# Transformer block: self-attention, two cross-attentions and a feed-forward layer

A Trainium2 kernel in raw Bass, and a series of changes to it. Each change is traced through the code, then its result is given.

Three attentions `A0`, `A1` and `A2` run in turn, and `PLAN` and the `UNDER_` lists hold the projections, normalisations and feed-forward products that go before, under and after them. Every engine walks the same lists: the tensor engine computes scores, transposes and products, the scalar engine takes exponentials and splits results into parts, the vector engine takes the row maxima and reads out outputs, Pool fills `Vst` and pads stacks, and the sync queue stores parts to DRAM and loads them back as stacks. Products listed between attentions use four PSUM banks in `ring`, and side work uses `SM`; a product may write a ring bank only after `READ` of the product four places earlier. Split results go through `SB` = 4 buffers, freed by `parts_stored` or `REST`. Counting semaphores such as `mm_ready`, `st_done`, `stack_in`, `pad_ready` and `vst_ready` order the engines.

## The inputs

The reference program's inputs, by name, type and shape:

~~~text
x: float32 [2, 1024, 256]
ctx_1024: float32 [2, 77, 256]
L0_xattn_Wq: float32 [256, 256]
L0_xattn_bq: float32 [256]
L0_xattn_Wk: float32 [256, 256]
L0_xattn_bk: float32 [256]
L0_xattn_Wv: float32 [256, 256]
L0_xattn_bv: float32 [256]
L1_xattn_sa_in_w: float32 [768, 256]
L1_xattn_sa_in_b: float32 [768]
L1_xattn_sa_out_w: float32 [256, 256]
L1_xattn_sa_out_b: float32 [256]
L1_xattn_ln1_g: float32 [256]
L1_xattn_ln1_b: float32 [256]
L1_xattn_cq_w: float32 [256, 256]
L1_xattn_cq_b: float32 [256]
L1_xattn_ck_w: float32 [256, 256]
L1_xattn_ck_b: float32 [256]
L1_xattn_cv_w: float32 [256, 256]
L1_xattn_cv_b: float32 [256]
L1_xattn_co_w: float32 [256, 256]
L1_xattn_co_b: float32 [256]
L1_xattn_ln2_g: float32 [256]
L1_xattn_ln2_b: float32 [256]
L1_xattn_w1: float32 [1024, 256]
L1_xattn_b1: float32 [1024]
L1_xattn_w2: float32 [256, 1024]
L1_xattn_b2: float32 [256]
L1_xattn_ln3_g: float32 [256]
L1_xattn_ln3_b: float32 [256]
~~~

## The kernel

This version passes the check below. Parts that the changes do not touch are left out, as marked.

~~~python
import itertools
import numpy as np
import concourse.bass as bass
from concourse import mybir
from contextlib import ExitStack
FP32 = mybir.dt.float32
BF16 = mybir.dt.bfloat16
F32R = mybir.dt.float32r
ALU = mybir.AluOpType
ACT = mybir.ActivationFunctionType
AX = mybir.AxisListType
BATCH, SEQ, DIM = 2, 1024, 256
HEADS = 16
HD = DIM // HEADS
CTX = 77
TOK = BATCH * SEQ
FF = 1024
EPS = 1e-5
SCALE = HD ** -0.5
P = 128
KC = DIM // P
NT = TOK // P
BLK = 512
NB = TOK // BLK
TPB = BLK // P
QUAD = 4
NG = BATCH * HEADS // QUAD
HALVES = SEQ // BLK
NQ = NG * HALVES
PARTS = 3
BANDS = [(0, 0), (0, 1), (0, 2), (1, 0), (1, 1), (2, 0)]
SROWS = len(BANDS) * HD
MROWS = SROWS + PARTS
PAIR = QUAD // 2
NHEAD = P // HD
HALF = P // 2
HPARTS = 2
K_BANDS, Q_BANDS = (0, 0, 1), (0, 1, 0)
HROWS = len(K_BANDS) * HD
HMROWS = HROWS + HPARTS
TWO_ONES = float(np.array([0x3F803F80], np.uint32).view(np.float32)[0])
SB = 4
C_BQ0, C_BK0, C_SAQ, C_SAK, C_CQ, C_CK, C_G1, C_B1, C_G2, C_B2, C_G3, C_B3, C_F1 = range(0, 26, 2)
B_V0, B_VS, B_SO, B_CV, B_CO, B_F2 = range(6)
PER = {"proj_q0": 2, "proj_k0": 2, "proj_kc": 2, "vals_c": 4, "t_ln1": 2, "proj_q1": 2,
       "proj_k1": 2, "vals_s": 4, "t_a1": 2, "out_1": 4, "t_ln2": 2, "proj_q2": 2,
       "t_a2": 2, "out_2": 4, "t_ln3": 2, "up": 8, "down": 4}
def block_of(stage, tb, first=0, count=None):
    return [(stage, tb, i) for i in range(first, first + (count or PER[stage]))]
def chunks(i, *stages, tb):
    return [(stage, tb, i) for stage in stages]
def one_in_two(first, work):
    return {first + 2 * n: [w] for n, w in enumerate(work)}
UNDER_A0 = {
    **{n: [("load", n), ("pads", "a1", n)] for n in range(NB)},
    8: [("load", 4), ("load", 5)],
    9: [("x1", 0)],
    10: [("norm", 0, 0), ("x1", 1), ("load", 6), ("load", 7)],
    11: [("norm", 0, 1)] + block_of("t_ln1", 0),
    12: block_of("proj_q1", 0) + block_of("t_ln1", 1),
    13: block_of("proj_k1", 0),
    14: block_of("proj_q1", 1),
    15: block_of("proj_k1", 1),
}
UNDER_A1 = {
    **one_in_two(67, block_of("t_a1", 0) + block_of("out_1", 0) + [("stats", 1, 0)]
                 + block_of("t_a1", 1) + [("norm", 1, 0)] + block_of("out_1", 1) + [("stats", 1, 1)]
                 + block_of("t_ln2", 0) + [("norm", 1, 1)] + chunks(0, "proj_q2", tb=0) + block_of("t_ln2", 1)
                 + chunks(0, "proj_q2", tb=1) + chunks(1, "proj_q2", tb=0) + chunks(1, "proj_q2", tb=1)),
    98: [("pads", "a2", 0), ("keys", "a2")],
    112: [("pads", "a2", 1)],
    114: [("values", "a2", 0)],
    115: [("stack", "a2", 0)],
    118: [("stack", "a2", 1)],
    119: [("max", "a2", 0), ("max", "a2", 1)],
    120: [("max", "a2", 2), ("max", "a2", 3)],
# ... lines 77 to 99 left out
CHORES = ("x1", "stats", "norm", "load", "keys", "stack", "pads", "values")
class Attention:
    def __init__(self, index, key_tiles, keys, lead, rows_ahead, rows_at, buffers, banks, under, split_by, lag):
        self.name = f"a{index}"
        self.kt = key_tiles
# ... lines 105 to 121 left out
    def units_of(self, t):
        n = self.units // self.kt
        return range(self.lead + t * n, min(self.lead + (t + 1) * n, NQ * self.units))
    def side(self, t):
        q, kt = divmod(t, self.kt)
        n = self.units // self.kt
        work = [((i + 1) * QUAD // n - 1, ("max", self.name, u)) for i, u in enumerate(self.units_of(t))]
        if kt == self.rows_at and q + self.rows_ahead < NQ:
            work.append((2, ("rows", self.name, q + self.rows_ahead)))
        if t >= 2 and (t - 2) % self.kt == self.kt - 1 and (t - 2) // self.kt < NQ:
            work.append((3, ("out", self.name, (t - 2) // self.kt)))
        more = [w for w in self.under.get(t, []) if w[0] not in CHORES]
        work += [(min(i, QUAD - 1) if len(more) > 1 else 2, w) for i, w in enumerate(more)]
        return sorted(work, key=lambda w: w[0])
# ... lines 136 to 142 left out
    def products(self, t):
        return [w for w in self.under.get(t, []) if w[0] in PER]
    def chores(self, t):
        return [w for w in self.under.get(t, []) if w[0] in CHORES]
# ... lines 147 to 154 left out
ATT = {att.name: att for att in (A0, A1, A2)}
AFTER_GROUP = {("a1", 1): (A0, 7), ("a1", 2): (A0, 7), ("a2", "keys"): (A1, 5),
               ("a2", 0): (A1, 5), ("a2", 1): (A1, 6), ("a2", 2): (A1, 6), ("a2", 3): (A1, 7)}
BEFORE_A0 = [("proj_k0", 0), ("proj_q0", 0), ("keys", "a0"), ("proj_q0", 1), ("stack", "a0", 0), ("vals_c", 0),
             ("values", "a0", 0), ("stack", "a0", 1), ("proj_q0", 2), ("stack", "a0", 2), ("proj_q0", 3),
             ("side", A0, 0, len(A0.before)), ("stack", "a0", 3)]
BEFORE_A1 = [("stack", "a1", 0), ("vals_s", 0), ("x1", 2), ("vals_s", 1), ("x1", 3),
             ("norm", 0, 2), ("side", A1, 0, 2), ("t_ln1", 2),
             ("norm", 0, 3), ("side", A1, 2, 4), ("t_ln1", 3), ("pads", "a1", NB)]
SPREAD = [(stage, tb, i, 1) for stage, tb in (("proj_q1", 2), ("proj_k1", 2), ("proj_q1", 3), ("proj_k1", 3))
          for i in range(KC)]
BEFORE_A1 += [w for i, chunk in enumerate(SPREAD) for w in (("side", A1, 2 * i + 4, 2 * i + 6), chunk)]
BEFORE_A1 += [("values", "a1", 0), ("proj_kc", 0), ("side", A1, 2 * len(SPREAD) + 4, len(A1.before)), ("stack", "a1", 1),
              ("vals_s", 2), ("vals_s", 3), ("stack", "a1", 2)]
BEFORE_A2 = []
AFTER_A2 = [("t_a2", 2), ("t_a2", 3), ("up", 0), ("out_2", 2), ("out_2", 3), ("norm", 2, 2), ("norm", 2, 3),
            ("up", 1), ("down", 0), ("t_ln3", 2), ("t_ln3", 3), ("up", 2), ("down", 1), ("up", 3),
            ("down", 2), ("down", 3)]
PLAN = [(BEFORE_A0, A0), (BEFORE_A1, A1), (BEFORE_A2, A2), (AFTER_A2, None)]
BOTH_DVE, BOTH_POOL = ("dve", "dve"), ("pool", "pool")
def ring_split_by(stage, tb):
    return BOTH_DVE if stage == "proj_k0" or stage == "proj_q0" and tb < 3 else BOTH_POOL
def last_half(tb):
    return (tb // HALVES) * (NQ // BATCH) + (QUAD - 1) * HALVES + tb % HALVES
def xattn_kernel(nc, xT_d, x_d, cT_d, ident_d, cols_d, rows_d, wq0, wk0, wv0, sa_w, so_w,
                 cqw, ckw, cvw, cow, w1, w2, out):
    q_parts = nc.dram_tensor("q_parts", [2, PARTS, BATCH * DIM, SEQ], BF16).ap()
    q_rows = nc.dram_tensor("q_rows", [BATCH * HEADS, HROWS, SEQ], FP32).ap()
    k_rows = nc.dram_tensor("k_rows", [BATCH * HEADS, HROWS, SEQ], FP32).ap()
    c_parts = nc.dram_tensor("c_parts", [2, PARTS, DIM, BATCH * CTX], BF16).ap()
    ctx = ExitStack()
    with ctx:
        def sb(name, shape, dt=FP32):
            return ctx.enter_context(nc.sbuf_tensor(name, shape, dt))
        def sem(name):
            return ctx.enter_context(nc.semaphore(name))
        fm = sb("fm", [P, KC, TOK])
        X = sb("X", [P, NT, DIM])
        A = sb("A", [P, NT, DIM])
        V = sb("V", [P, NG, SEQ // P, QUAD * HD])
# ... lines 195 to 204 left out
        Qst = [stacks[:, n, 1] for n in range(A1.buffers)]
        def short_stack(tile):
            return tile.bitcast(BF16).rearrange("p (h t) -> p h t", h=QUAD)
        Kb = [short_stack(tile.rearrange("p n t -> p (n t)")) for tile in Kst]
# ... lines 209 to 212 left out
        QST = {"a0": [Vb[0], Vb[1], Qb[2], Qb[1]], "a1": Qst, "a2": [Qb[2], Qb[0], Kb[0], Qb[1]]}
# ... lines 214 to 242 left out
        SM = ctx.enter_context(nc.psum_tensor("SM", [P, 4, BLK], FP32))
        ST = ctx.enter_context(nc.psum_tensor("ST", [P, 3, BLK], FP32))
        PV = ctx.enter_context(nc.psum_tensor("PV", [P, BLK], FP32))
        ring = [ST[:, 0, :], ST[:, 1, :], ST[:, 2, :], PV[:, :]]
        def side_bank(att, w):
            n = 4 // att.banks
            k = (PLACE[w] - SIDE_0[att.name]) % att.banks
            return SM[:, k * n:(k + 1) * n, :].rearrange("p n c -> p (n c)")
        def values_of(t):
            b, i = divmod(t, SEQ // P)
            return V[:, b * QUAD:(b + 1) * QUAD, i, :]
        in_k0 = sem("in_k0")
        in_ctx = sem("in_ctx")
        in_ident = sem("in_ident")
        in_xT = [sem(f"in_xT{n}") for n in range(NB)]
        in_x = sem("in_x")
        in_w = sem("in_w")
        in_cols = sem("in_cols")
        in_b = sem("in_b")
        in_ffn = sem("in_ffn")
        ident_ready = sem("ident_ready")
        bias_scaled = sem("bias_scaled")
        pool_step = sem("pool_step")
        pad_ready = sem("pad_ready")
# ... lines 267 to 305 left out
        BEFORE = {"a1": "a0", "a2": "a1"}
        LAST_CHUNK = {"a0": "proj_q0", "a1": "proj_k1", "a2": "proj_q2"}
        PADS = {"a1": [3, 4, 4], "a2": [5, 6, 6, 7]}
        QP = {"a0": q_parts[0], "a1": q_rows, "a2": q_parts[1]}
        KP = {"a0": c_parts[0], "a1": k_rows, "a2": c_parts[1]}
        VC = {"a0": Vc[:, 0], "a2": Vc[:, 1]}
        SPLITS = {
            "proj_q0": (w_q0, 0, C_BQ0, SCALE, "x", q_parts[0]),
            "proj_k0": (w_k0, 0, C_BK0, 1.0, "c", c_parts[0]),
            "proj_kc": (w_ck, 0, C_CK, 1.0, "c", c_parts[1]),
            "proj_q1": (w_sa, 0, C_SAQ, 1.0, "x", q_rows),
            "proj_k1": (w_sa, DIM, C_SAK, 1.0, "x", k_rows),
            "proj_q2": (w_cq, 0, C_CQ, SCALE, "x", q_parts[1]),
        }
        BANDED = {"proj_q1": Q_BANDS, "proj_k1": K_BANDS}
        GAINS = {"t_ln1": (C_G1, C_B1), "t_ln2": (C_G2, C_B2), "t_ln3": (C_G3, C_B3)}
        READER = {"vals_c": v_ready, "vals_s": v_ready, "out_1": x_added[1], "out_2": x_added[2], "down": x_added[3],
                  "up": hid_ready}
        READ, PLACE, CHUNK, REST, DONE, NTH, CHUNKS = {}, {}, {}, {}, {}, {}, []
        ring_order, counts, SIDE_0, RING_END = [], {}, {}, {}
        def enlist_chunk(w, engines):
# ... lines 327 to 364 left out
        def side_in_bank(w):
            return side_done, PLACE[w] + 1
        def input_of(w):
            stage, tb, _i = w
            if stage in GAINS:
                return norm_ready, (int(stage[-1]) - 1) * NT + (tb + 1) * TPB
            if stage in ("t_a1", "t_a2"):
                return READ["out", "a" + stage[-1], last_half(tb)]
            if stage == "proj_q0":
                return in_xT[tb], 32 if tb == 0 else 16
            if stage == "down":
                return hid_ready, (tb + 1) * (FF // P)
            before = {"proj_q1": "t_ln1", "proj_k1": "t_ln1", "vals_s": "t_ln1", "proj_q2": "t_ln2",
                      "out_1": "t_a1", "out_2": "t_a2", "up": "t_ln3"}
            if stage in before:
                return READ[before[stage], tb, KC - 1]
            return (in_k0, 16 * 2) if stage == "proj_k0" else (in_ctx, 16 * 3)
        def width_of(w):
            return BLK if SPLITS[w[0]][4] == "x" else BATCH * CTX
        def stored(eng, w):
            for k in range(SB):
                if CHUNK[w] >= k:
                    eng.wait_ge(*store_of(CHUNK[w] - (CHUNK[w] - k) % SB))
        def store_of(n):
            return parts_stored[n % SB], 16 * sum(len(BANDED.get(w[0], (0,))) for w in CHUNKS[n % SB:n + 1:SB])
        def buffer_free(eng, n):
            if n >= SB:
                eng.wait_ge(*(store_of(n - SB) if CHUNKS[n][0] in BANDED or CHUNKS[n - SB][0] in BANDED else REST[n - SB]))
        def rows_sent(att, q):
            before = {"a0": 0, "a1": 16 * NQ // 2, "a2": 16 * (1 + QUAD) * NQ // 2}[att.name]
            return rows_in[q % 2], before + 16 * (QUAD if att.whole else 1) * (q // 2 + 1)
        def short_of(att, q):
            return q if att is A0 else NQ + q
        block = ctx.enter_context(nc.Block())
        @block.sync
        def _(sp):
            def load(tile, src, done):
                sp.dma_start(tile, src.rearrange("(k p) n -> p k n", p=P)).then_inc(done, 16)
            load(ctxT[:, :, :], cT_d, in_k0)
            load(w_k0[:, :, :], wk0, in_k0)
# ... lines 405 to 414 left out
            def late_load(what):
                if what < NB:
                    tokens = slice(what * TPB, (what + 1) * TPB)
                    sp.dma_start(X[:, tokens, :], x_d.rearrange("(t p) d -> p t d", p=P)[:, tokens, :]) \
                      .then_inc(in_x, 16)
                else:
                    tile, src = ((w_sa, sa_w), (w_so, so_w), (w_cq, cqw), (w_co, cow))[what - NB]
                    load(tile[:, :, :], src, in_w)
            def store_parts(w):
                stage, tb, mc = w
                n, width = CHUNK[w], width_of(w)
                if stage in BANDED:
                    b, c = divmod(tb * BLK, SEQ)
                    dst = SPLITS[stage][5][b * HEADS + mc * NHEAD:b * HEADS + (mc + 1) * NHEAD, :, c:c + width]
                    sp.wait_ge(*READ[w])
                    for band, part in enumerate(BANDED[stage]):
                        sp.dma_start(dst[:, band * HD:(band + 1) * HD, :], parts32[:, n % SB, part, :].bitcast(FP32)) \
                          .then_inc(parts_stored[n % SB], 16)
                    return
                if width == BLK:
                    b, c = divmod(tb * BLK, SEQ)
                    dst = SPLITS[stage][5][:, b * DIM + mc * P:b * DIM + (mc + 1) * P, c:c + width]
                else:
                    dst = SPLITS[stage][5][:, mc * P:(mc + 1) * P, :]
                sp.wait_ge(*DONE[n])
                sp.dma_start(dst.rearrange("r p t -> p r t"), split[:, n % SB, :, 0:width]) \
                  .then_inc(parts_stored[n % SB], 16)
            def stack(att, g):
                n = g % att.buffers
                if g >= att.buffers:
                    sp.wait_ge(st_done, (att.t0 + (g - att.buffers + 1) * HALVES * att.kt) * QUAD)
                elif (att.name, g) in AFTER_GROUP:
                    old, last = AFTER_GROUP[att.name, g]
                    sp.wait_ge(st_done, (old.t0 + (last + 1) * HALVES * old.kt) * QUAD)
                if g % 2 == 0:
                    stored(sp, (LAST_CHUNK[att.name], 2 * (g // QUAD) + 1, g % QUAD // 2))
                if att.whole:
                    if g < att.buffers:
                        sp.wait_ge(pad_ready, PADS["a1"][g])
                    heads = slice(g * QUAD, (g + 1) * QUAD)
                    for side in range(2):
                        low = side * HALF
                        sp.dma_start(Qst[n][low + HROWS:low + HMROWS, :, :].rearrange("r n t -> r (n t)")
                                     .rearrange("r (c t) -> r c t", t=P).bitcast(FP32),
                                     zeros[:, :].unsqueeze(1).to_broadcast([HPARTS, PAIR * SEQ // P, P])) \
                          .then_inc(stack_in[att.name][n], 16)
                        sp.dma_start(Qst[n][low:low + HROWS, :, :].bitcast(FP32), q_rows[heads]
                                     .rearrange("(n s) r t -> s r n t", s=2)[side]).then_inc(stack_in[att.name][n], 16)
                        sp.dma_start(Kst[n][low:low + HROWS, :, :].bitcast(FP32), k_rows[heads]
                                     .rearrange("(n s) r t -> s r n t", s=2)[side]).then_inc(stack_in[att.name][n], 16)
                    return
                heads = slice(g * QUAD * HD, (g + 1) * QUAD * HD)
                for band, (_kpart, qpart) in enumerate(BANDS):
                    rows = slice(band * HD, (band + 1) * HD)
                    sp.dma_start(QST[att.name][n][rows, :, :],
                                 QP[att.name][qpart, heads, :].rearrange("(h d) t -> d h t", d=HD)) \
                      .then_inc(stack_in[att.name][n], 16)
            def chore(w):
                att = ATT[w[1]] if w[0] in ("keys", "stack") else None
                if w[0] == "keys":
                    if att is A0:
                        stored(sp, ("proj_k0", 0, 1))
                    else:
                        old, last = AFTER_GROUP["a2", "keys"]
                        sp.wait_ge(st_done, (old.t0 + (last + 1) * HALVES * old.kt) * QUAD)
                    for band, (kpart, _qpart) in enumerate(BANDS):
                        sp.dma_start(Kc[band * HD:(band + 1) * HD, :, :],
# ... lines 482 to 485 left out
                elif w[0] == "stack":
                    stack(att, w[2])
            def side(w):
                if w[0] == "rows":
                    att, q = ATT[w[1]], w[2]
                    g, j = divmod(q, HALVES)
                    if att is not A1 and j == 0 and g < att.buffers:
                        sp.wait_ge(pad_ready, 1 if att is A0 else PADS["a2"][g])
                    sp.wait_ge(*READ[w])
                    if att.whole:
                        for c in range(QUAD):
                            side, n = divmod(c, PAIR)
                            rows = slice(side * HALF + HROWS, side * HALF + HMROWS)
                            sp.dma_start(Qst[g % att.buffers][rows, n, j * BLK:(j + 1) * BLK].bitcast(FP32),
                                         mrow32[c * HPARTS * TPB:(c + 1) * HPARTS * TPB, q % 2, :].bitcast(FP32)) \
                              .then_inc(rows_in[q % 2], 16)
                        return
                    sp.dma_start(QST[att.name][g % att.buffers][SROWS:MROWS, :, j * BLK:(j + 1) * BLK],
                                 mrow[:, q % 2, :]).then_inc(rows_in[q % 2], 16)
            def between(stages):
                for stage, tb, *more in stages:
                    if stage == "side":
                        for w in tb.before[more[0]:more[1]]:
                            side(w)
                    elif stage in SPLITS:
                        for w in block_of(stage, tb, *more):
                            store_parts(w)
                    elif stage in CHORES:
                        chore((stage, tb, *more))
# ... lines 515 to 531 left out
            attention(A1)
            sp.wait_ge(vst_ready, A1.g0 + NG)
            load(w_1, w1, in_ffn)
            load(w_2, w2, in_ffn)
            between(BEFORE_A2)
            attention(A2)
            for t in range(NT):
                sp.wait_ge(x_added[3], t + 1)
                sp.dma_start(out[t * P:(t + 1) * P, :], X[:, t, :]).then_inc(out_done, 16)
            sp.wait_ge(out_done, 16 * NT)
        @block.tensor
        def _(pe):
            mm = nc.tensor.matmul
            BY_TOKEN = {"vals_s": (w_sa, 2 * DIM), "out_1": (w_so, 0), "out_2": (w_co, 0)}
            def product(w, ps):
                stage, tb, i = w
                if i == 0:
                    pe.wait_ge(*input_of(w))
                if w == ("proj_q1", 0, 0):
                    pe.wait_ge(in_w, 16 * 4)
                if stage in SPLITS:
                    weight, w0, *_r = SPLITS[stage]
                    width = width_of(w)
                    src, c0 = (fm, tb * BLK) if width == BLK else (ctxT, 0)
                    for k in range(KC):
                        last = mm(ps[:, 0:width], weight[:, k, w0 + i * P:w0 + (i + 1) * P],
# ... lines 558 to 587 left out
            def side(host, w):
                i, first = PLACE[w], SIDE_0[host.name]
                if i - first >= host.banks:
                    pe.wait_ge(side_read, i - host.banks + 1)
                elif first > 0:
                    pe.wait_ge(side_read, first)
                ps = side_bank(host, w)
                kind = w[0]
                att, which = (ATT[w[1]], w[2]) if kind in ("max", "rows", "out") else (None, None)
                if kind == "max":
                    q, v = divmod(which, att.units)
                    g, j = divmod(q, HALVES)
                    Q = QST[att.name][g % att.buffers]
                    if which == 0 and not att.whole:
                        pe.wait_ge(keys_in, 16 * len(BANDS) * (1 if att is A0 else 2))
                    if v == 0 and j == 0:
                        pe.wait_ge(stack_in[att.name][g % att.buffers],
                                   16 * (6 if att.whole else len(BANDS)) * (g // att.buffers + 1))
                    if att.whole:
                        tile, n, c = v // 4, v // 2 % 2, v % 2
                        c0 = j * BLK + tile * P
                        for s in range(2):
                            rows = slice(s * HALF, (s + 1) * HALF)
                            last = mm(ps[:, s * BLK:(s + 1) * BLK], Q[rows, n, c0:c0 + P],
# ... lines 612 to 617 left out
                elif kind == "rows":
                    if PLACE[w] < A0.lead + 2:
                        pe.wait_ge(ident_ready, 1)
                    pe.wait_ge(mp_ready, att.q0 + which + 1)
                    if att.whole:
                        last = nc.tensor.transpose(ps[0:TPB * HPARTS * QUAD, 0:P], mp32[:, which % 2, :].bitcast(FP32),
# ... lines 624 to 627 left out
                elif kind == "out":
                    pe.wait_ge(pv_out, att.q0 + which + 1)
                    for n in range(TPB):
                        last = nc.tensor.transpose(ps[:, n * P:(n + 1) * P],
# ... lines 632 to 635 left out
            def between(stages):
                for stage, tb, *more in stages:
                    if stage == "side":
                        for w in tb.before[more[0]:more[1]]:
                            side(tb, w)
                    elif stage in PER:
                        for w in block_of(stage, tb, *more):
                            r = PLACE[w]
                            if r >= len(ring):
                                pe.wait_ge(*READ[ring_order[r - len(ring)]])
                            product(w, ring[r % len(ring)]).then_inc(mm_ready, 1)
            def ring_empty(att):
# ... lines 648 to 702 left out
            attention(A2)
            pe.wait_ge(in_ffn, 32)
            between(AFTER_A2)
        @block.scalar
        def _(act):
            act_fn = nc.scalar.activation
            act.dma_start(cols[:, :], cols_d).then_inc(in_cols, 16)
            act.dma_start(ident[:, :], ident_d).then_inc(in_ident, 16)
            act.wait_ge(in_cols, 16)
            act.wait_ge(bias_scaled, 1)
            def first_part(w):
                n, width = CHUNK[w], width_of(w)
                act.wait_ge(*READ[w])
                if n >= SB:
                    act.wait_ge(*store_of(n - SB))
                act_fn(split[:, n % SB, 0, 0:width], q32[:, n % SB, 0:width], ACT.Copy).then_inc(part1_ready, 1)
            def high(w, ps):
                n = CHUNK[w]
                c = SPLITS[w[0]][2] + w[2]
                buffer_free(act, n)
                act_fn(parts32[:, n % SB, 0, :], ps[:, 0:BLK], ACT.Identity, bias=cols[:, c:c + 1]).then_inc(high_ready, 1)
            def second_part(w):
                n, width = CHUNK[w], width_of(w)
                act.wait_ge(*REST[n])
                act_fn(split[:, n % SB, 1, 0:width], r32[:, n % SB, 0:width], ACT.Copy).then_inc(part2_ready, 1)
            def between(stages):
                for stage, tb, *more in stages:
                    for w in block_of(stage, tb, *more) if stage in PER else []:
                        ps, i = ring[PLACE[w] % len(ring)], w[2]
                        if stage in BANDED:
                            act.wait_ge(mm_ready, PLACE[w] + 1)
                            high(w, ps)
                        elif stage in SPLITS:
                            n, width = CHUNK[w], width_of(w)
                            c = SPLITS[stage][2] + i
                            act.wait_ge(mm_ready, PLACE[w] + 1)
                            buffer_free(act, n)
                            act_fn(q32[:, n % SB, 0:width], ps[:, 0:width], ACT.Identity,
                                   bias=cols[:, c:c + 1], scale=SPLITS[stage][3]).then_inc(q32_ready, 1)
                            first_part(w)
                            if w == block_of(stage, tb, *more)[-1]:
                                for done in block_of(stage, tb, *more):
                                    second_part(done)
                        elif stage in ("t_a1", "t_a2"):
                            act.wait_ge(mm_ready, PLACE[w] + 1)
                            act_fn(fm[:, i, tb * BLK:(tb + 1) * BLK], ps, ACT.Copy).then_inc(fm_ready, 1)
                        elif stage in GAINS:
                            gain, bias = GAINS[stage]
                            act.wait_ge(mm_ready, PLACE[w] + 1)
                            act_fn(fm[:, i, tb * BLK:(tb + 1) * BLK], ps, ACT.Identity,
                                   bias=cols[:, bias + i:bias + i + 1],
                                   scale=cols[:, gain + i:gain + i + 1]).then_inc(fm_ready, 1)
                        elif stage == "up":
                            act.wait_ge(mm_ready, PLACE[w] + 1)
                            if i == 0 and tb >= 2:
                                act.wait_ge(mm_ready, PLACE["down", tb - 2, TPB - 1] + 1)
                            act_fn(hid[tb % 2][:, i, :], ps, ACT.Gelu, bias=cols[:, C_F1 + i:C_F1 + i + 1]) \
                                .then_inc(hid_ready, 1)
            def values_out(att, q):
                act.wait_ge(pv_done, att.t0 + (q + 1) * att.kt)
                if q >= 2:
                    act.wait_ge(*side_in_bank(("out", att.name, q - 2)))
                elif att is not A0:
                    act.wait_ge(*side_in_bank(("out", BEFORE[att.name], NQ + q - 2)))
                act_fn(pvT[:, q % 2, :], PV[:, :], ACT.Copy).then_inc(pv_out, 1)
            def attention(att):
                for t in range(att.last):
                    q = t // att.kt - 1 if t % att.kt == 0 and 1 <= t <= att.steps else None
                    if t < att.steps and att.t0 + t >= 2:
                        act.wait_ge(pv_done, att.t0 + t - 1)
                    for h in range(QUAD):
                        if t < att.steps:
                            n = (att.t0 + t) * QUAD + h
                            act.wait_ge(st_done, n + 1)
                            act_fn(prob[0:att.keys, t % 2, h, :], ST[0:att.keys, n % 3, :], ACT.Exp,
                                   scale=SCALE if att.whole else 1.0).then_inc(exp_done, 1)
                        if h == (3 if att.whole else 1) and q is not None:
                            values_out(att, q)
                        for slot, w in att.side(t):
                            if slot == h and w[0] in BANDED:
                                act.wait_ge(*side_in_bank(w))
                                high(w, side_bank(att, w))
                    for w in att.products(t - att.lag[0]):
                        if w[0] in SPLITS and w[0] not in BANDED:
                            first_part(w)
                    for w in att.products(t - att.lag[1]):
                        if w[0] in SPLITS and w[0] not in BANDED:
                            second_part(w)
            between(BEFORE_A0)
            act.wait_ge(pad_ready, 2)
            attention(A0)
            between(BEFORE_A1)
# ... lines 795 to 801 left out
            def groups_of(x):
                return x.rearrange("p (g c) -> p g c", g=QUAD)
# ... lines 804 to 862 left out
            def side(host, w):
                ps = side_bank(host, w)
                kind = w[0]
                att, which = (ATT[w[1]], w[2]) if kind in ("max", "rows", "out") else (None, None)
                if kind == "max":
                    q, v = divmod(which, att.units)
                    if v == 0 and att.q0 + q >= 2:
                        dve.wait_ge(mp_ready, att.q0 + q - 1)
                    dve.wait_ge(*side_in_bank(w))
                    if att.whole:
                        tile, n, c = v // 4, v // 2 % 2, v % 2
                        ins = vec.tensor_reduce(nm2[:, q % 2, c, tile, 2 * n:2 * n + 2],
                                                ps.rearrange("p (s k) -> p s k", s=2), AX.X, ALU.max, negate=True)
                    else:
                        ins = vec.tensor_reduce(nm[:, q % 2, v, :],
                                                ps[:, 0:QUAD * CTX].rearrange("p (h k) -> p h k", h=QUAD),
                                                AX.X, ALU.max, negate=True)
                elif kind == "rows":
                    if which >= 2:
                        dve.wait_ge(*rows_sent(att, which - 2))
                    elif att is not A0:
                        dve.wait_ge(*rows_sent(ATT[BEFORE[att.name]], NQ + which - 2))
                    dve.wait_ge(*side_in_bank(w))
                    ins = vec.tensor_copy(mrow32[:, which % 2, :], ps[0:TPB * HPARTS * QUAD, 0:P]) if att.whole else \
                        vec.tensor_copy(mrow[:, which % 2, :], ps.bitcast(BF16)[0:PARTS * QUAD, 0:BLK])
                elif kind == "out":
                    g, j = divmod(which, HALVES)
                    heads = ps[:, 0:BLK].rearrange("p (i h c) -> p i h c", i=TPB, h=QUAD)
                    dve.wait_ge(*side_in_bank(w))
                    vec.reciprocal(rden[:, which % 2], heads[:, :, :, HD:HD + 1].rearrange("p i h c -> p i (h c)")) \
                        .then_inc(rd_done, 1)
                    dve.wait_ge(rd_done, att.q0 + which + 1)
                    b, h0 = g // QUAD, (g % QUAD) * QUAD
                    t0 = b * (SEQ // P) + j * TPB
                    dst = A[:, t0:t0 + TPB, h0 * HD:(h0 + QUAD) * HD].rearrange("p i (h d) -> p i h d", h=QUAD)
                    ins = vec.tensor_tensor(dst, heads[:, :, :, 0:HD],
                                            rden[:, which % 2].unsqueeze(3).to_broadcast([P, TPB, QUAD, HD]),
                                            ALU.mult)
                else:
                    dve.wait_ge(*side_in_bank(w))
                    ins = read_out(w, ps)
                ins.then_inc(side_read, 1)
                if kind == "max" and att.whole and v == att.units - 1:
                    halves = [nm2[:, q % 2, c].rearrange("p i (n s) -> p s n i", s=2) for c in range(2)]
                    dve.wait_ge(*READ[w])
                    vec.tensor_tensor(na[:, q % 2].rearrange("p (s n) i -> p s n i", s=2), halves[0], halves[1],
                                      ALU.min).then_inc(max_ready, 1)
# ... lines 910 to 919 left out
            def between(stages):
                for stage, tb, *more in stages:
                    if stage == "side":
                        for w in tb.before[more[0]:more[1]]:
                            side(tb, w)
                    elif stage in CHORES:
                        chore((stage, tb, *more))
                    elif stage in BANDED:
                        for w in block_of(stage, tb, *more):
                            dve.wait_ge(mm_ready, PLACE[w] + 1)
                            read_out(w, ring[PLACE[w] % len(ring)]).then_inc(low_ready, 1)
                    elif stage in SPLITS:
                        if ring_split_by(stage, tb) == BOTH_DVE:
                            for w in block_of(stage, tb, *more):
                                rest(w)
                            for w in block_of(stage, tb, *more):
                                third_part(w)
                    elif stage in READER and stage != "up":
                        for w in block_of(stage, tb, *more):
                            dve.wait_ge(mm_ready, PLACE[w] + 1)
                            read_out(w, ring[PLACE[w] % len(ring)]).then_inc(READ[w][0], 1)
                        if stage in ("out_1", "out_2"):
                            statistics(int(stage[-1]), tb)
# ... lines 943 to 968 left out
        def _(pool):
            gp = nc.gpsimd
            steps = [0]
            used = [0]
            def step(ins):
                ins.then_inc(pool_step, 1)
                steps[0] += 1
                pool.wait_ge(pool_step, steps[0])
            def space():
                used[0] += 1
                return gp.memset(spacer[:, used[0]:used[0] + 1], 0.0)
            def pad(tile, first, value):
                step(gp.memset(tile[first:first + 32].bitcast(FP32), value))
            def padded():
                step(space())
                space().then_inc(pad_ready, 1)
                step(space())
            for tile in QST["a0"]:
# ... lines 987 to 989 left out
            padded()
            step(gp.memset(Vst[:, :, :, :, :], 0.0))
            step(gp.memset(Vst[:, :, :, :, HD:HD + 1], 1.0))
            step(gp.memset(prob[64:P, :, :, :], 0.0))
            step(gp.memset(nexp[:, :], -0.5))
            padded()
            def stationary(att, g):
                if g >= 2:
                    pool.wait_ge(pv_done, att.t0 + (g - 1) * HALVES * att.kt)
                elif att is not A0:
                    old = ATT[BEFORE[att.name]]
                    pool.wait_ge(pv_done, old.t0 + (NG - 1 + g) * HALVES * old.kt)
                    if att is A2:
                        step(space())
                        step(gp.memset(Vst[64:P, g % 2, 0, :, :], 0.0))
                        step(gp.memset(Vst[0:CTX, g % 2, 0, :, HD:HD + 1], 1.0))
                if att is A0 and g == 0:
                    pool.wait_ge(v_ready, PER["vals_c"])
                if att.whole:
                    if g % QUAD == 0:
                        pool.wait_ge(*READ["vals_s", 2 * (g // QUAD) + 1, TPB - 1])
                    gp.tensor_copy(Vst[:, g % 2, :, :, 0:HD], V[:, g].rearrange("p k (h d) -> p k h d", h=QUAD)) \
                        .then_inc(vst_ready, 1)
                else:
                    b, h0 = g // QUAD, (g % QUAD) * QUAD
                    src = VC[att.name][0:CTX, b, h0 * HD:(h0 + QUAD) * HD]
                    gp.tensor_copy(Vst[0:CTX, g % 2, 0, :, 0:HD], src.rearrange("p (h d) -> p h d", h=QUAD)) \
                        .then_inc(vst_ready, 1)
            def pads(att, part):
                step(space())
                if att is A1:
                    if part < 2:
                        pad(Kst[part], 32, 1.0)
                        pad(Kst[part], SROWS, 1.0)
                    elif part == 2:
                        pad(Qst[0], 32, 0.0)
                        pad(Qst[0], SROWS, 0.0)
                        padded()
                    elif part == NB:
                        pool.wait_ge(st_done, A0.steps * QUAD)
                        pad(Qst[1], 32, 0.0)
                        pad(Qst[2], 32, 0.0)
                        pad(Kst[2], 32, 1.0)
                        pad(Kst[2], SROWS, 1.0)
                        padded()
                    step(space())
                    return
                pool.wait_ge(st_done, (att.t0 - (2 - part) * HALVES * A1.kt) * QUAD)
                if part == 0:
                    pad(Kst[2], SROWS, TWO_ONES)
                    pad(Qst[2], SROWS, 0.0)
                elif part == 1:
                    pad(Qst[0], SROWS, 0.0)
                    pad(Kst[0], SROWS, 0.0)
                else:
                    pad(Qst[1], SROWS, 0.0)
                padded()
            def side(w):
                if w[0] != "max" or w[2] % ATT[w[1]].units != ATT[w[1]].units - 1:
                    return
                q = w[2] // ATT[w[1]].units
                n = ATT[w[1]].q0 + q
                pool.wait_ge(*READ[w])
                if q >= 2:
                    pool.wait_ge(*side_in_bank(("rows", w[1], q - 2)))
                elif w[1] in BEFORE:
                    pool.wait_ge(*side_in_bank(("rows", BEFORE[w[1]], NQ + q - 2)))
                if w[1] == "a1":
                    pool.wait_ge(max_ready, q + 1)
                    a, m = na[:, q % 2], mp32[:, q % 2].rearrange("p (c r i) -> p c r i", c=QUAD, r=HPARTS)
                    gp.tensor_copy(m[:, :, 0, :], a).then_inc(mp_high, 1)
                    pool.wait_ge(mp_high, q + 1)
                    gp.tensor_tensor(m[:, :, 1, :], a, m[:, :, 0, :].bitcast(FP32), ALU.subtract).then_inc(mp_ready, 1)
                    return
                n = short_of(ATT[w[1]], q)
                a, r, m = nm[:, q % 2], nr[:, q % 2], mp[:, q % 2]
                gp.tensor_copy(m[:, :, 0, :], a).then_inc(mp_p1, 1)
                pool.wait_ge(mp_p1, n + 1)
                gp.tensor_tensor(r, a, m[:, :, 0, :], ALU.subtract).then_inc(mp_r1, 1)
                pool.wait_ge(mp_r1, n + 1)
                gp.tensor_copy(m[:, :, 1, :], r).then_inc(mp_p2, 1)
                pool.wait_ge(mp_p2, n + 1)
                gp.tensor_tensor(m[:, :, 2, :], r, m[:, :, 1, :], ALU.subtract).then_inc(mp_ready, 1)
            def rsqrt(n, tb):
                pool.wait_ge(mv_ready, n * NT + (tb + 1) * TPB)
                a = rstd[:, tb * TPB:(tb + 1) * TPB]
                gp.tensor_scalar(a, mv[:, tb * TPB:(tb + 1) * TPB, 1], EPS, None, ALU.add).then_inc(var_ready, 1)
                pool.wait_ge(var_ready, n * NB + tb + 1)
                gp.tensor_tensor(a, a, nexp[:, 0:TPB], ALU.pow).then_inc(rstd_ready, 1)
            def add_bias(n, tb):
# ... lines 1080 to 1100 left out
            def between(stages):
                for stage, tb, *more in stages:
                    if stage == "side":
                        for w in tb.before[more[0]:more[1]]:
                            side(w)
                    elif stage in CHORES:
                        chore((stage, tb, *more))
                        if stage == "norm":
                            add_bias(tb, *more)
                    elif stage in ("out_1", "out_2"):
                        rsqrt(int(stage[-1]), tb)
                    elif stage in SPLITS and stage not in BANDED and ring_split_by(stage, tb) == BOTH_POOL:
                        for w in block_of(stage, tb, *more):
                            rest(w)
                        for w in block_of(stage, tb, *more):
                            third_part(w)
# ... lines 1117 to 1141 left out
def kernel(**inputs):
# ... lines 1143 to 1164 left out
    for name, a in arrays:
        a = _np.ascontiguousarray(a)
        feeds[f"in_{name}"] = a
        args.append(nc.dram_tensor(f"in_{name}", a.shape, _mybir.dt.from_np(a.dtype), kind="ExternalInput").ap())
    args.append(nc.dram_tensor("out_0", (TOK, DIM), _mybir.dt.float32, kind="ExternalOutput").ap())
# ... lines 1170 to 1173 left out
~~~

## The check

Each version is built for the chip and then run in the instruction-level simulator with its race detector on. The run must end, and the outputs must be finite and agree with the reference within bounds. A version can fail by a data race (a PSUM bank conflict among them), a semaphore race, a deadlock, NaN or inf, wrong values, a read of memory that it has not written, or a refusal by the build. The simulator fills memory that was never written with NaN and refuses most reads of bytes that still belong to an earlier tile.

## Change 1, to the kernel above

~~~diff
--- before.py
+++ after.py
@@ -164,8 +164,8 @@
 SPREAD = [(stage, tb, i, 1) for stage, tb in (("proj_q1", 2), ("proj_k1", 2), ("proj_q1", 3), ("proj_k1", 3))
           for i in range(KC)]
 BEFORE_A1 += [w for i, chunk in enumerate(SPREAD) for w in (("side", A1, 2 * i + 4, 2 * i + 6), chunk)]
-BEFORE_A1 += [("values", "a1", 0), ("proj_kc", 0), ("side", A1, 2 * len(SPREAD) + 4, len(A1.before)), ("stack", "a1", 1),
-              ("vals_s", 2), ("vals_s", 3), ("stack", "a1", 2)]
+BEFORE_A1 += [("values", "a1", 0), ("side", A1, 2 * len(SPREAD) + 4, len(A1.before)), ("stack", "a1", 1),
+              ("vals_s", 2), ("vals_s", 3), ("proj_kc", 0), ("stack", "a1", 2)]
 BEFORE_A2 = []
 AFTER_A2 = [("t_a2", 2), ("t_a2", 3), ("up", 0), ("out_2", 2), ("out_2", 3), ("norm", 2, 2), ("norm", 2, 3),
             ("up", 1), ("down", 0), ("t_ln3", 2), ("t_ln3", 3), ("up", 2), ("down", 1), ("up", 3),
@@ -1027,14 +1027,15 @@
                         padded()
                     elif part == NB:
                         pool.wait_ge(st_done, A0.steps * QUAD)
+                        step(space())
                         pad(Qst[1], 32, 0.0)
                         pad(Qst[2], 32, 0.0)
                         pad(Kst[2], 32, 1.0)
                         pad(Kst[2], SROWS, 1.0)
                         padded()
-                    step(space())
                     return
                 pool.wait_ge(st_done, (att.t0 - (2 - part) * HALVES * A1.kt) * QUAD)
+                step(space())
                 if part == 0:
                     pad(Kst[2], SROWS, TWO_ONES)
                     pad(Qst[2], SROWS, 0.0)
~~~

The change moves `("proj_kc", 0)` in `BEFORE_A1` behind the `vals_s` blocks, and in `pads` puts a `step(space())` after each `st_done` wait while dropping the trailing one for `A1`. Two things are to be checked: whether every Pool write in `pads` stays ordered against the Pool instructions around it, and whether all engines agree on the new ring place and buffer turn of `proj_kc`.

`step` adds one to `pool_step` and waits for that count, so every `pad` is complete before Pool issues anything further. Each call of `pads` still begins with `step(space())`. The Trainium skill's GPSIMD Engine Reference says that consecutive Pool instructions are no barrier between Q7 cores, but that an instruction completes only when all eight cores are done, and each core works in order. Waiting for that memset leaves no earlier Pool instruction open at the first `pad`. The dropped trailing step stood behind a stepped `pad`, behind `padded()`, which ends on a step, or, for part 3, behind the leading step.

All engines walk `BEFORE_A1` and meet `proj_kc` behind the eight `vals_s` products. PE waits for the read of `vals_s` products 0 and 1 of block 3 before reusing their banks. `vals_s` is not in `SPLITS`, so 2 + 8 + 8 + 8 = 26 chunks still precede: `proj_kc` stays chunks 26 and 27 in buffers 2 and 3, freed by the stores of chunks 22 and 23. `("stack", "a1", 1)`, now ahead of its stores, waits for `pad_ready` 4 from the earlier `("pads", "a1", NB)`.

Verdict: it passes the check.

Result: the version passed the check.

## Change 2, to the kernel above

~~~diff
--- before.py
+++ after.py
@@ -179,8 +179,8 @@
 def xattn_kernel(nc, xT_d, x_d, cT_d, ident_d, cols_d, rows_d, wq0, wk0, wv0, sa_w, so_w,
                  cqw, ckw, cvw, cow, w1, w2, out):
     q_parts = nc.dram_tensor("q_parts", [2, PARTS, BATCH * DIM, SEQ], BF16).ap()
-    q_rows = nc.dram_tensor("q_rows", [BATCH * HEADS, HROWS, SEQ], FP32).ap()
-    k_rows = nc.dram_tensor("k_rows", [BATCH * HEADS, HROWS, SEQ], FP32).ap()
+    q_rows = nc.dram_tensor("q_rows", [BATCH * HEADS, HPARTS * HD, SEQ], FP32).ap()
+    k_rows = nc.dram_tensor("k_rows", [BATCH * HEADS, HPARTS * HD, SEQ], FP32).ap()
     c_parts = nc.dram_tensor("c_parts", [2, PARTS, DIM, BATCH * CTX], BF16).ap()
     ctx = ExitStack()
     with ctx:
@@ -317,7 +317,7 @@
             "proj_k1": (w_sa, DIM, C_SAK, 1.0, "x", k_rows),
             "proj_q2": (w_cq, 0, C_CQ, SCALE, "x", q_parts[1]),
         }
-        BANDED = {"proj_q1": Q_BANDS, "proj_k1": K_BANDS}
+        BANDED = {"proj_q1": range(HPARTS), "proj_k1": range(HPARTS)}
         GAINS = {"t_ln1": (C_G1, C_B1), "t_ln2": (C_G2, C_B2), "t_ln3": (C_G3, C_B3)}
         READER = {"vals_c": v_ready, "vals_s": v_ready, "out_1": x_added[1], "out_2": x_added[2], "down": x_added[3],
                   "up": hid_ready}
@@ -458,10 +458,12 @@
                                      .rearrange("r (c t) -> r c t", t=P).bitcast(FP32),
                                      zeros[:, :].unsqueeze(1).to_broadcast([HPARTS, PAIR * SEQ // P, P])) \
                           .then_inc(stack_in[att.name][n], 16)
-                        sp.dma_start(Qst[n][low:low + HROWS, :, :].bitcast(FP32), q_rows[heads]
-                                     .rearrange("(n s) r t -> s r n t", s=2)[side]).then_inc(stack_in[att.name][n], 16)
-                        sp.dma_start(Kst[n][low:low + HROWS, :, :].bitcast(FP32), k_rows[heads]
-                                     .rearrange("(n s) r t -> s r n t", s=2)[side]).then_inc(stack_in[att.name][n], 16)
+                        both, high = slice(0, HPARTS * HD), slice(0, HD)
+                        for tile, src, at in ((Qst[n], q_rows, (0, HPARTS * HD)), (Kst[n], k_rows, (HD, 0))):
+                            for rows, first in zip((both, high), at):
+                                sp.dma_start(tile[low + first:low + first + rows.stop, :, :].bitcast(FP32),
+                                             src[heads, rows].rearrange("(n s) r t -> s r n t", s=2)[side]) \
+                                  .then_inc(stack_in[att.name][n], 16)
                     return
                 heads = slice(g * QUAD * HD, (g + 1) * QUAD * HD)
                 for band, (_kpart, qpart) in enumerate(BANDS):
@@ -489,19 +491,15 @@
                 if w[0] == "rows":
                     att, q = ATT[w[1]], w[2]
                     g, j = divmod(q, HALVES)
-                    if att is not A1 and j == 0 and g < att.buffers:
-                        sp.wait_ge(pad_ready, 1 if att is A0 else PADS["a2"][g])
+                    if not att.whole:
+                        return
                     sp.wait_ge(*READ[w])
-                    if att.whole:
-                        for c in range(QUAD):
-                            side, n = divmod(c, PAIR)
-                            rows = slice(side * HALF + HROWS, side * HALF + HMROWS)
-                            sp.dma_start(Qst[g % att.buffers][rows, n, j * BLK:(j + 1) * BLK].bitcast(FP32),
-                                         mrow32[c * HPARTS * TPB:(c + 1) * HPARTS * TPB, q % 2, :].bitcast(FP32)) \
-                              .then_inc(rows_in[q % 2], 16)
-                        return
-                    sp.dma_start(QST[att.name][g % att.buffers][SROWS:MROWS, :, j * BLK:(j + 1) * BLK],
-                                 mrow[:, q % 2, :]).then_inc(rows_in[q % 2], 16)
+                    for c in range(QUAD):
+                        side, n = divmod(c, PAIR)
+                        rows = slice(side * HALF + HROWS, side * HALF + HMROWS)
+                        sp.dma_start(Qst[g % att.buffers][rows, n, j * BLK:(j + 1) * BLK].bitcast(FP32),
+                                     mrow32[c * HPARTS * TPB:(c + 1) * HPARTS * TPB, q % 2, :].bitcast(FP32)) \
+                          .then_inc(rows_in[q % 2], 16)
             def between(stages):
                 for stage, tb, *more in stages:
                     if stage == "side":
@@ -602,7 +600,7 @@
                         pe.wait_ge(keys_in, 16 * len(BANDS) * (1 if att is A0 else 2))
                     if v == 0 and j == 0:
                         pe.wait_ge(stack_in[att.name][g % att.buffers],
-                                   16 * (6 if att.whole else len(BANDS)) * (g // att.buffers + 1))
+                                   16 * (10 if att.whole else len(BANDS)) * (g // att.buffers + 1))
                     if att.whole:
                         tile, n, c = v // 4, v // 2 % 2, v % 2
                         c0 = j * BLK + tile * P
@@ -725,8 +723,19 @@
                 n, width = CHUNK[w], width_of(w)
                 act.wait_ge(*REST[n])
                 act_fn(split[:, n % SB, 1, 0:width], r32[:, n % SB, 0:width], ACT.Copy).then_inc(part2_ready, 1)
+            def send_rows(w):
+                att, q = ATT[w[1]], w[2]
+                g, j = divmod(q, HALVES)
+                if j == 0 and g < att.buffers:
+                    act.wait_ge(pad_ready, 1 if att is A0 else PADS["a2"][g])
+                act.wait_ge(*READ[w])
+                act.dma_start(QST[att.name][g % att.buffers][SROWS:MROWS, :, j * BLK:(j + 1) * BLK],
+                              mrow[:, q % 2, :]).then_inc(rows_in[q % 2], 16)
             def between(stages):
                 for stage, tb, *more in stages:
+                    for w in tb.before[more[0]:more[1]] if stage == "side" else []:
+                        if w[0] == "rows" and not ATT[w[1]].whole:
+                            send_rows(w)
                     for w in block_of(stage, tb, *more) if stage in PER else []:
                         ps, i = ring[PLACE[w] % len(ring)], w[2]
                         if stage in BANDED:
@@ -782,6 +791,9 @@
                             if slot == h and w[0] in BANDED:
                                 act.wait_ge(*side_in_bank(w))
                                 high(w, side_bank(att, w))
+                    for _slot, w in att.side(t):
+                        if w[0] == "rows" and not ATT[w[1]].whole:
+                            send_rows(w)
                     for w in att.products(t - att.lag[0]):
                         if w[0] in SPLITS and w[0] not in BANDED:
                             first_part(w)
~~~

The change stores each part of `q_rows` and `k_rows` once, builds the repeated bands in `stack`, and issues the `mrow` DMAs of `a0` and `a2` from the scalar queue. Two things are to be checked: whether the rows loaded into `Qst` and `Kst` match `Q_BANDS` and `K_BANDS` under the `stack_in` count, and whether `send_rows` writes `QST` only after the buffer's earlier readers have finished.

`BANDED` is `range(2)`, so `store_parts` sends part 0 to rows 0-15 and part 1 to rows 16-31 of each head in two DMAs, and `store_of` counts two. `stack` puts `both` (32 rows) of `q_rows` at `low` and `high` (16 rows) at `low + 32`: parts 0, 1, 0, which is `Q_BANDS`. For `k_rows`, `both` goes to `low + 16` and `high` to `low`: 0, 0, 1, which is `K_BANDS`. One zeros DMA and four loads on each of two sides make ten, and PE waits for `16 * 10` per turn.

For the first group on each of the four tiles, `send_rows` waits on `pad_ready`: for `A0` that is the padding at the start, and for `A2` it is raised by `pads`, which itself waits on `st_done`. For a later group it waits on `READ[w]`, the vector copy of PE's transpose. That transpose waited on `mp_ready`, raised after the group's maxima, and PE's first `max` product of the group waited on `stack_in`. Sync issues those loads only after `st_done` covers group g - 4. The chain puts the DMA behind every score that read rows 96-98. `rows_in` still gains 16 per DMA.

Verdict: it passes the check.

Result: the version passed the check.

## Change 3, on top of change 2

~~~diff
--- before.py
+++ after.py
@@ -163,9 +163,10 @@
              ("norm", 0, 3), ("side", A1, 2, 4), ("t_ln1", 3), ("pads", "a1", NB)]
 SPREAD = [(stage, tb, i, 1) for stage, tb in (("proj_q1", 2), ("proj_k1", 2), ("proj_q1", 3), ("proj_k1", 3))
           for i in range(KC)]
-BEFORE_A1 += [w for i, chunk in enumerate(SPREAD) for w in (("side", A1, 2 * i + 4, 2 * i + 6), chunk)]
+BEFORE_A1 += [w for i, chunk in enumerate(SPREAD)
+              for w in (("side", A1, 2 * i + 4, 2 * i + 6), chunk, *[("vals_s", 2, i // 2, 1)][:i % 2])]
 BEFORE_A1 += [("values", "a1", 0), ("proj_kc", 0), ("side", A1, 2 * len(SPREAD) + 4, len(A1.before)), ("stack", "a1", 1),
-              ("vals_s", 2), ("vals_s", 3), ("stack", "a1", 2)]
+              ("vals_s", 3), ("stack", "a1", 2)]
 BEFORE_A2 = []
 AFTER_A2 = [("t_a2", 2), ("t_a2", 3), ("up", 0), ("out_2", 2), ("out_2", 3), ("norm", 2, 2), ("norm", 2, 3),
             ("up", 1), ("down", 0), ("t_ln3", 2), ("t_ln3", 3), ("up", 2), ("down", 1), ("up", 3),
@@ -427,8 +428,8 @@
                     b, c = divmod(tb * BLK, SEQ)
                     dst = SPLITS[stage][5][b * HEADS + mc * NHEAD:b * HEADS + (mc + 1) * NHEAD, :, c:c + width]
                     sp.wait_ge(*READ[w])
-                    for band, part in enumerate(BANDED[stage]):
-                        sp.dma_start(dst[:, band * HD:(band + 1) * HD, :], parts32[:, n % SB, part, :].bitcast(FP32)) \
+                    for part in BANDED[stage]:
+                        sp.dma_start(dst[:, part * HD:(part + 1) * HD, :], parts32[:, n % SB, part, :].bitcast(FP32)) \
                           .then_inc(parts_stored[n % SB], 16)
                     return
                 if width == BLK:
~~~

The change spreads the four `vals_s` products of block 2 between the `SPREAD` chunks and indexes the stores in `store_parts` by `part`. Two things are to be checked: whether the ring places and `v_ready` counts of the single `vals_s` products follow one order on every engine, and whether each DMA in `store_parts` writes the rows of `q_rows` and `k_rows` that `stack` reads.

`[("vals_s", 2, i // 2, 1)][:i % 2]` is empty for even `i` and yields product 0, 1, 2, 3 behind chunks 1, 3, 5, 7. `block_of` turns each entry into one product. PE and the vector engine both walk `BEFORE_A1`; the scalar engine, Pool and sync have no branch for `vals_s`. PE adds one to `mm_ready` per product, and the vector engine waits for `PLACE[w] + 1` in the same order. PE takes a bank only after `READ` of the product four places back, which its reader, the vector or the scalar engine, meets earlier in the list. Product 0 waits for `READ["t_ln1", 2, 1]`, whose entry stands before `SPREAD`. `v_ready` still runs 4 for `vals_c`, 8 and 12 for blocks 0 and 1, 16 for block 2, 20 for block 3, so the waits of `stationary` at groups 0 and 4 keep 12 and 20.

`BANDED[stage]` is `range(2)`. The loop sends part 0 to rows 0-15 and part 1 to rows 16-31. `stack` reads rows 0-31 as `both` and rows 0-15 as `high`, all of them written. Two DMAs per chunk match the `len` of 2 in `store_of`.

Verdict: it passes the check.

Result: the version passed the check.

## Change 4, on top of change 2

~~~diff
--- before.py
+++ after.py
@@ -179,8 +179,8 @@
 def xattn_kernel(nc, xT_d, x_d, cT_d, ident_d, cols_d, rows_d, wq0, wk0, wv0, sa_w, so_w,
                  cqw, ckw, cvw, cow, w1, w2, out):
     q_parts = nc.dram_tensor("q_parts", [2, PARTS, BATCH * DIM, SEQ], BF16).ap()
-    q_rows = nc.dram_tensor("q_rows", [BATCH * HEADS, HPARTS * HD, SEQ], FP32).ap()
-    k_rows = nc.dram_tensor("k_rows", [BATCH * HEADS, HPARTS * HD, SEQ], FP32).ap()
+    q_rows = nc.dram_tensor("q_rows", [BATCH * HEADS, HROWS, SEQ], FP32).ap()
+    k_rows = nc.dram_tensor("k_rows", [BATCH * HEADS, HROWS, SEQ], FP32).ap()
     c_parts = nc.dram_tensor("c_parts", [2, PARTS, DIM, BATCH * CTX], BF16).ap()
     ctx = ExitStack()
     with ctx:
@@ -427,8 +427,8 @@
                     b, c = divmod(tb * BLK, SEQ)
                     dst = SPLITS[stage][5][b * HEADS + mc * NHEAD:b * HEADS + (mc + 1) * NHEAD, :, c:c + width]
                     sp.wait_ge(*READ[w])
-                    for band, part in enumerate(BANDED[stage]):
-                        sp.dma_start(dst[:, band * HD:(band + 1) * HD, :], parts32[:, n % SB, part, :].bitcast(FP32)) \
+                    for part in BANDED[stage]:
+                        sp.dma_start(dst[:, part * HD:(part + 1) * HD, :], parts32[:, n % SB, part, :].bitcast(FP32)) \
                           .then_inc(parts_stored[n % SB], 16)
                     return
                 if width == BLK:
~~~

The change gives `q_rows` and `k_rows` `HROWS` rows per head again and picks destination rows in `store_parts` by `part`. Two things are to be checked: whether every row that `stack` reads from `q_rows` and `k_rows` has been written by `store_parts`, and whether the slices `src[heads, rows]` still address the intended heads and parts under the larger row count.

`BANDED` remains `range(HPARTS)`, that is parts 0 and 1. `store_parts` writes `dst[:, part * HD:(part + 1) * HD, :]`, rows 0-15 and rows 16-31 of every head, in two DMAs, and `store_of` counts two for each chunk. The tensors now have `HROWS` = 48 rows per head, so rows 32-47 are never written. `stack` takes `both = slice(0, 32)` and `high = slice(0, 16)`; its four loads per side stop at row 31. The third band of `Qst` and the first of `Kst` come from `high`, not from DRAM rows 32-47. No unwritten row is read, and the `stored` wait in front of the loads keeps its counts.

The slice `src[heads, rows]` picks heads `g * 4` to `g * 4 + 3` in dimension 0 and rows in dimension 1. A larger row count only lengthens the step from head to head, from 32 to 48 rows of `SEQ`. `rearrange("(n s) r t -> s r n t", s=2)[side]` then selects heads `4g + 2n + side`, with shape 32 or 16 by 2 by 1024, equal to the tile slice. The store indexes heads first too, so parts and heads stay matched.

Verdict: it passes the check.

Result: the version passed the check.

## Change 5, to the kernel above

~~~diff
--- before.py
+++ after.py
@@ -163,9 +163,10 @@
              ("norm", 0, 3), ("side", A1, 2, 4), ("t_ln1", 3), ("pads", "a1", NB)]
 SPREAD = [(stage, tb, i, 1) for stage, tb in (("proj_q1", 2), ("proj_k1", 2), ("proj_q1", 3), ("proj_k1", 3))
           for i in range(KC)]
-BEFORE_A1 += [w for i, chunk in enumerate(SPREAD) for w in (("side", A1, 2 * i + 4, 2 * i + 6), chunk)]
+BEFORE_A1 += [w for i, chunk in enumerate(SPREAD)
+              for w in (("side", A1, 2 * i + 4, 2 * i + 6), chunk, *[("vals_s", 2, i // 2, 1)][:i % 2])]
 BEFORE_A1 += [("values", "a1", 0), ("proj_kc", 0), ("side", A1, 2 * len(SPREAD) + 4, len(A1.before)), ("stack", "a1", 1),
-              ("vals_s", 2), ("vals_s", 3), ("stack", "a1", 2)]
+              ("vals_s", 3), ("stack", "a1", 2)]
 BEFORE_A2 = []
 AFTER_A2 = [("t_a2", 2), ("t_a2", 3), ("up", 0), ("out_2", 2), ("out_2", 3), ("norm", 2, 2), ("norm", 2, 3),
             ("up", 1), ("down", 0), ("t_ln3", 2), ("t_ln3", 3), ("up", 2), ("down", 1), ("up", 3),
~~~

The change moves the four `vals_s` products of block 2 from after `("stack", "a1", 1)` to single places between the `SPREAD` chunks. Two things are to be checked: whether each ring bank is read out before the product that next takes its place writes it, and whether the `v_ready` counts in `READ` match the order in which the vector engine reads the `vals_s` products.

`[:i % 2]` places one `vals_s` product of block 2 behind every second chunk. Counted from the first `SPREAD` chunk, chunks take places 0, 1, 3, 4, 6, 7, 9, 10 and the values 2, 5, 8, 11. PE waits for `READ[ring_order[r - len(ring)]]` before each: place 5 waits for the chunk at 1, place 6 for the values at 2. For values, `READ` is the vector engine's `v_ready`. For a chunk, `store_parts` waits on `READ[w]` alone before sending both the scalar engine's part 0 and the vector engine's part 1, so it covers both readers of the bank. The vector engine meets the entries in the same list order and waits for `mm_ready` at `PLACE[w] + 1`, so a read four places back never depends on the later product.

`v_ready` gains one per product in the vector engine's order: `vals_c` to 4, blocks 0 and 1 to 12, block 2 to 16, block 3 to 20. Block 2 still stands before block 3 and its products run 0 to 3, so these counts hold. `stationary` waits for products 3 of blocks 1 and 3, 12 and 20. `vals_s` makes no chunk, so buffer turns stay put.

Verdict: it passes the check.

Result: the version passed the check.
